# Rescheduling the self-attention row-maximum units 6 and 7, the key-score and value phases, and the first-layer filler matmuls across the trip boundary

A Trainium2 kernel in raw Bass, reviewed for correctness before it was run.

## The reference

~~~python
import numpy as np
import jax
import jax.numpy as jnp
def _softmax(x, axis=-1):
    return jax.nn.softmax(x, axis=axis)
def _gelu(x):
    return jax.nn.gelu(x, approximate=True)
def _silu(x):
    return jax.nn.silu(x)
def _sigmoid(x):
    return jax.nn.sigmoid(x)
def _layernorm(x, axis=-1, eps=1e-05):
    m = jnp.mean(x, axis=axis, keepdims=True)
    v = jnp.var(x, axis=axis, keepdims=True)
    return (x - m) / jnp.sqrt(v + eps)
def _scatter_add(tgt, idx, src, axis=0):
    return tgt.at[idx].add(src)
def _segment_sum(src, seg, n):
    return jax.ops.segment_sum(src, seg, n)
kernel_name = 'mk_decoder_postln_d1_seqx_r4_8e2ea2'
def setup_inputs(seed: int=0):
    np.random.seed(seed)
    _w = jnp.asarray
    def _rec_inputs():
        import jax
        import jax.numpy as jnp
        _rk = jax.random.key(seed)
        x = -0.0002928 + 1 * jax.random.normal(jax.random.fold_in(_rk, 1), (32, 256, 256), jnp.float32)
        _lenS = 256 - jax.random.randint(jax.random.fold_in(_rk, 7), (32,), 0, max(1, 256 // 4) + 1, jnp.int32)
        _lenS2 = 77 - jax.random.randint(jax.random.fold_in(_rk, 8), (32,), 0, max(1, 77 // 4) + 1, jnp.int32)
        _ctx_1024P = jax.random.normal(jax.random.fold_in(_rk, 11), (32, 16, 256), jnp.float32)
        _ctx_1024c = jax.random.dirichlet(jax.random.fold_in(_rk, 511), 0.3 * jnp.ones((16,), jnp.float32), (32, 77))
        _ctx_1024t = jnp.einsum('bsk,bkd->bsd', _ctx_1024c, _ctx_1024P)
        _ctx_1024t = _ctx_1024t * jax.lax.rsqrt(jnp.mean(jnp.square(_ctx_1024t)) + 1e-12) * 0.953939
        ctx_1024 = 4.13588e-05 + 0.999923 * (_ctx_1024t + 0.3 * jax.random.normal(jax.random.fold_in(_rk, 611), (32, 77, 256), jnp.float32))
        return (x, ctx_1024)
    x, ctx_1024 = _rec_inputs()
    def _L0_attn_setup():
        import jax, jax.numpy as jnp
        import numpy as np
        N_HEADS = 16
        key = jax.random.key(seed)
        k1, k2, k3 = jax.random.split(key, 3)
        B, S, D = (2, 512, 256)
        x = jax.random.normal(k1, (B, S, D), dtype=jnp.float32)
        w_qkv = jax.random.normal(k2, (D, 3 * D), dtype=jnp.float32) * 0.02
        b_qkv = jnp.zeros((3 * D,), dtype=jnp.float32)
        w_proj = jax.random.normal(k3, (D, D), dtype=jnp.float32) * 0.02
        b_proj = jnp.zeros((D,), dtype=jnp.float32)
        return {'x': x, 'w_qkv': w_qkv, 'b_qkv': b_qkv, 'w_proj': w_proj, 'b_proj': b_proj}
    _L0_attn_all = _L0_attn_setup()
    _L0_attn_in = {k: v for k, v in _L0_attn_all.items() if k in ('w_qkv', 'b_qkv', 'w_proj', 'b_proj')}
    del _L0_attn_all
    def _L0_xattn_setup():
        import jax, jax.numpy as jnp
        import numpy as np
        HIDDEN = 256
        HEADS = 16
        HEAD_DIM = 64
        key = jax.random.key(seed)
        ks = jax.random.split(key, 7)
        B, Q, K = (2, 512, 1024)
        s = 1.0 / np.sqrt(HIDDEN)
        return {'query': jax.random.normal(ks[0], (B, Q, HIDDEN), dtype=jnp.float32), 'key': jax.random.normal(ks[1], (B, K, HIDDEN), dtype=jnp.float32), 'value': jax.random.normal(ks[2], (B, K, HIDDEN), dtype=jnp.float32), 'w_q': jax.random.normal(ks[3], (HIDDEN, HEADS * HEAD_DIM), dtype=jnp.float32) * s, 'w_k': jax.random.normal(ks[4], (HIDDEN, HEADS * HEAD_DIM), dtype=jnp.float32) * s, 'w_v': jax.random.normal(ks[5], (HIDDEN, HEADS * HEAD_DIM), dtype=jnp.float32) * s, 'w_o': jax.random.normal(ks[6], (HEADS * HEAD_DIM, HIDDEN), dtype=jnp.float32) * s}
    _L0_xattn_all = _L0_xattn_setup()
    _L0_xattn_in = {k: v for k, v in _L0_xattn_all.items() if k in ('w_q', 'w_k', 'w_v', 'w_o')}
    del _L0_xattn_all
    def _L0_ffn_setup():
        import jax, jax.numpy as jnp
        import numpy as np
        import math
        D_IN = 256
        FEATURES = (1024, 1024, 256)
        BATCH, SEQ = (8, 512)
        def _conn_dense(kernel_bool, x):
            w = jnp.where(kernel_bool, jnp.float32(1.0), jnp.float32(-1.0))
            return x @ w
        key = jax.random.key(seed)
        kx, kk0, kk1, kk2 = jax.random.split(key, 4)
        x = jax.random.normal(kx, (BATCH, SEQ, D_IN), dtype=jnp.float32)
        k0 = jax.random.randint(kk0, (2 * D_IN, FEATURES[0]), 0, 2).astype(jnp.bool_)
        k1 = jax.random.randint(kk1, (FEATURES[0], FEATURES[1]), 0, 2).astype(jnp.bool_)
        k2 = jax.random.randint(kk2, (FEATURES[1], FEATURES[2]), 0, 2).astype(jnp.bool_)
        s0 = jnp.asarray(1.0 / math.sqrt(2 * D_IN), dtype=jnp.float32)
        s1 = jnp.asarray(1.0 / math.sqrt(FEATURES[0]), dtype=jnp.float32)
        s2 = jnp.asarray(1.0 / math.sqrt(FEATURES[1]), dtype=jnp.float32)
        return {'x': x, 'k0': k0, 'k1': k1, 'k2': k2, 's0': s0, 's1': s1, 's2': s2}
    _L0_ffn_all = _L0_ffn_setup()
    _L0_ffn_in = {k: v for k, v in _L0_ffn_all.items() if k in ('k0', 'k1', 'k2', 's0', 's1', 's2')}
    del _L0_ffn_all
    return {'x': x, 'ctx_1024': ctx_1024, 'L0_attn_w_qkv': _L0_attn_in['w_qkv'], 'L0_attn_b_qkv': _L0_attn_in['b_qkv'], 'L0_attn_w_proj': _L0_attn_in['w_proj'], 'L0_attn_b_proj': _L0_attn_in['b_proj'], 'L0_xattn_w_q': _L0_xattn_in['w_q'], 'L0_xattn_w_k': _L0_xattn_in['w_k'], 'L0_xattn_w_v': _L0_xattn_in['w_v'], 'L0_xattn_w_o': _L0_xattn_in['w_o'], 'L0_ffn_k0': _L0_ffn_in['k0'], 'L0_ffn_k1': _L0_ffn_in['k1'], 'L0_ffn_k2': _L0_ffn_in['k2'], 'L0_ffn_s0': _L0_ffn_in['s0'], 'L0_ffn_s1': _L0_ffn_in['s1'], 'L0_ffn_s2': _L0_ffn_in['s2']}
def reference(x, ctx_1024, L0_attn_w_qkv, L0_attn_b_qkv, L0_attn_w_proj, L0_attn_b_proj, L0_xattn_w_q, L0_xattn_w_k, L0_xattn_w_v, L0_xattn_w_o, L0_ffn_k0, L0_ffn_k1, L0_ffn_k2, L0_ffn_s0, L0_ffn_s1, L0_ffn_s2):
    import jax
    import jax.numpy as jnp
    def _L0_attn_ref(x, w_qkv, b_qkv, w_proj, b_proj):
        import jax, jax.numpy as jnp
        import numpy as np
        N_HEADS = 16
        B, S, D = x.shape
        H = N_HEADS
        hd = D // H
        scale = 1.0 / jnp.sqrt(jnp.asarray(hd, dtype=x.dtype))
        qkv = x @ w_qkv + b_qkv
        q, k, v = jnp.split(qkv, 3, axis=-1)
        q = q.reshape(B, S, H, hd).transpose(0, 2, 1, 3)
        k = k.reshape(B, S, H, hd).transpose(0, 2, 1, 3)
        v = v.reshape(B, S, H, hd).transpose(0, 2, 1, 3)
        scores = jnp.einsum('bhqd,bhkd->bhqk', q, k) * scale
        causal = jnp.tril(jnp.ones((S, S), dtype=bool))
        scores = jnp.where(causal, scores, -jnp.inf)
        attn = jax.nn.softmax(scores, axis=-1)
        out = jnp.einsum('bhqk,bhkd->bhqd', attn, v)
        out = out.transpose(0, 2, 1, 3).reshape(B, S, D)
        return out @ w_proj + b_proj
    def _L0_xattn_ref(query, key, value, w_q, w_k, w_v, w_o):
        import jax, jax.numpy as jnp
        import numpy as np
        HIDDEN = 256
        HEADS = 16
        HEAD_DIM = 64
        B, Q, _ = query.shape
        Kl = key.shape[1]
        scale = HEAD_DIM ** (-0.5)
        q = (query @ w_q).reshape(B, Q, HEADS, HEAD_DIM).transpose(0, 2, 1, 3)
        k = (key @ w_k).reshape(B, Kl, HEADS, HEAD_DIM).transpose(0, 2, 1, 3)
        v = (value @ w_v).reshape(B, Kl, HEADS, HEAD_DIM).transpose(0, 2, 1, 3)
        scores = jnp.einsum('bhqd,bhkd->bhqk', q, k) * scale
        attn = jax.nn.softmax(scores, axis=-1)
        out = jnp.einsum('bhqk,bhkd->bhqd', attn, v)
        out = out.transpose(0, 2, 1, 3).reshape(B, Q, HEADS * HEAD_DIM)
        return out @ w_o
    def _L0_ffn_ref(x, k0, k1, k2, s0, s1, s2):
        import jax, jax.numpy as jnp
        import numpy as np
        import math
        D_IN = 256
        FEATURES = (1024, 1024, 256)
        BATCH, SEQ = (8, 512)
        def _conn_dense(kernel_bool, x):
            w = jnp.where(kernel_bool, jnp.float32(1.0), jnp.float32(-1.0))
            return x @ w
        h = jnp.concatenate([x, -x], axis=-1)
        h = s0 * _conn_dense(k0, h)
        h = jax.nn.relu(h) * 2
        h = s1 * _conn_dense(k1, h)
        h = jax.nn.relu(h) * 2
        h = s2 * _conn_dense(k2, h)
        return h
    x = _layernorm(x + _L0_attn_ref(x, L0_attn_w_qkv, L0_attn_b_qkv, L0_attn_w_proj, L0_attn_b_proj), axis=-1)
    x = _layernorm(x + _L0_xattn_ref(x, ctx_1024, ctx_1024, L0_xattn_w_q, L0_xattn_w_k, L0_xattn_w_v, L0_xattn_w_o), axis=-1)
    x = _layernorm(x + _L0_ffn_ref(x, L0_ffn_k0, L0_ffn_k1, L0_ffn_k2, L0_ffn_s0, L0_ffn_s1, L0_ffn_s2), axis=-1)
    return x
_drawn_inputs = setup_inputs
def setup_inputs(seed=0):
    import zlib
    import numpy as np
    out = dict(_drawn_inputs(seed))
    spreads = {'L0_attn_b_qkv': (0.0, 0.341), 'L0_attn_b_proj': (0.0, 0.1)}
    factors = {'L0_attn_w_qkv': 4.793}
    for name, (base, spread) in spreads.items():
        noise = np.random.default_rng([zlib.crc32(name.encode()), seed]).standard_normal(out[name].shape)
        drawn = base * np.exp(spread * noise) if base else spread * noise
        out[name] = jnp.asarray(drawn.astype(out[name].dtype))
    for name, factor in factors.items():
        out[name] = (out[name] * factor).astype(out[name].dtype)
    return out
~~~

## The kernel before

This version passed the check below.

Parts that the change does not touch are left out, as marked.

~~~python
from contextlib import ExitStack
import concourse.bass as bass
from concourse import mybir
F32 = mybir.dt.float32
F32R = mybir.dt.float32r
F16 = mybir.dt.float16
BF16 = mybir.dt.bfloat16
U8 = mybir.dt.uint8
ALU = mybir.AluOpType
ACT = mybir.ActivationFunctionType
AX_X = mybir.AxisListType.X
P = 128
MASKED = -1e30
LOWEST = -3e38
EPS = 1e-5
def nth(i, per, k):
    return i * per + k
def decoder_layer(nc, x, ctx, w_qkv, b_qkv, w_proj, b_proj, w_q, w_k, w_v, w_o, k0, k1, k2, s0, s1, s2, out):
    B, S, D = x.shape
    SK = ctx.shape[1]
    H = 16
    HD = D // H
    XD = w_q.shape[1] // H
    F = k1.shape[0]
    KD = D // P
    TB = S // P
    NP = H // 2
    KX = w_q.shape[1] // P
    KF = F // P
    R1_SCALE = 1.0 / 16
    CT = 112
    GROUPS = (4, 4, 4, 4, 3, 3)
    TILE0 = tuple(sum(GROUPS[:n]) for n in range(len(GROUPS)))
    NG = len(GROUPS)
    N_CONST = 11
    HG = H // 2
    GROUP_ROWS = HG * SK
    VT = -(-GROUP_ROWS // P)
    LAST_ROWS = GROUP_ROWS - (VT - 1) * P
    assert sum(GROUPS) * CT == B * SK
    SELF_SCALE = float(HD) ** -0.5
    CROSS_SCALE = float(XD) ** -0.5
    ROW_M = 3 * HD
    with ExitStack() as stack:
        def sb(name, shape, dt):
            return stack.enter_context(nc.sbuf_tensor(name, shape, dt))
        def sem(name):
            return stack.enter_context(nc.semaphore(name))
# ... lines 49 to 80 left out
        with ExitStack() as first:
            def sb1(name, shape, dt):
                return first.enter_context(nc.sbuf_tensor(name, shape, dt))
            stage = sb1("stage", [P, KD * H * XD], F32)
            c_in = [sb1(f"c_in{n}", [CT, 4, D], F32) for n in range(2)]
            with ExitStack() as loaded:
                wk, wv, wo = (loaded.enter_context(nc.sbuf_tensor(name, [P, KD * H * XD], F32)) for name in ("wk", "wv", "wo"))
# ... lines 88 to 111 left out
        with ExitStack() as loaded:
            vo = loaded.enter_context(nc.sbuf_tensor("vo", [P, 2 * VT, D], F32))
# ... lines 114 to 134 left out
        ps = stack.enter_context(nc.psum_tensor("ps", [P, 8, 512], F32))
# ... lines 136 to 164 left out
        a_x1t, a_q2, a_e2, a_p2t, a_vo, a_r0, a_r1, a_y3 = (
            sem("a_" + n) for n in "x1t q2 e2 p2t vo r0 r1 y3".split())
        d_xt, d_qk, d_v, d_x2t, d_mx, d_rc, d_on, d_ol, d_y1, d_x1, d_x1t = (
            sem("d_" + n) for n in "xt qk v x2t mx rc on ol y1 x1 x1t".split())
        d_m2, d_b2, d_s2, d_i2, d_p2t, d_y2, d_x2, d_r0, d_r1, d_y3, d_out = (
# ... lines 170 to 179 left out
        k2_d = nc.dram_tensor("k2_scratch", [KX, P, B * SK], F32, kind="Internal").ap()
        vo_d = nc.dram_tensor("vo_scratch", [2, B * SK, HG * D], F32, kind="Internal").ap()
        vo_rows = vo_d.rearrange("g t (h d) -> g (t h) d", h=HG)
        zero_d = nc.dram_tensor("zero_scratch", [2, NP, S], F32, kind="Internal").ap()
# ... lines 184 to 190 left out
        def qkv_pieces(dst):
            pieces = [(stage_qkv[:, :, 2 * D:], dst[:, :, 2 * D:])]
            for kk in range(KD):
                for m in range(2 * KD):
                    src = stage_qkv[:, kk, (m // 2) * D:(m // 2 + 1) * D].rearrange("p (n e d) -> p e d n", e=2, d=HD)
                    pieces.append((src[:, m % 2], dst[:, kk, m * P:(m + 1) * P].rearrange("p (d n) -> p d n", n=NP)))
            return pieces
        def first_part(w, c):
            if w.shape[1] == KX:
                return w[:, 0:2, :] if c == 0 else w[:, 2:, :]
            return w[:, :, 0:2 * P] if c == 0 else w[:, :, 2 * P:]
        CONTEXT_WEIGHTS = ((wv, wv_h, wv_l), (wk, wk_h, wk_l), (wo, wo_h, wo_l))
        def split_pieces(job, part):
            if job == 3:
                return qkv_pieces((wqkv_h, wqkv_l)[part]) + [(stage_p, (wp_h, wp_l)[part][:])]
            return [(stage_q, (wq_h, wq_l)[part][:])]
        SPLIT_SCALE = {3: 1.0, 4: CROSS_SCALE}
        def tile_at(g, n):
            return n if g == 0 else (VT + 1 + n if n < VT - 1 else VT)
        def tile_rows(n):
            return P if n < VT - 1 else LAST_ROWS
        def unit_probs(t):
            h = 2 * (t % 4)
            return p2[:, :, t // 4, :, h:h + 2].rearrange("p b k e -> p b e k")
        def self_bank(n):
            return 6 if n > 2 and n % 2 else 2
        VO_CHUNKS = ((P, 0, VT - 1), (LAST_ROWS, VT - 1, VT + 1), (P, VT + 1, 2 * VT))
        P2T_UNITS = ((0, 1), (2, 3), (4,))
        @block.sync
        def _(sp):
            def load_ctx(g):
                if g >= 2:
                    sp.wait_ge(pe_ct, g - 1)
                n = GROUPS[g]
                rows = ctx_rows[TILE0[g] * CT:(TILE0[g] + n) * CT, :]
                sp.dma_start(c_in[g % 2][:, 0:n, :], rows.rearrange("(a p) d -> p a d", p=CT))\
                  .then_inc(c_loaded[g % 2], 16)
            def save_keys(g, j):
                k = KX * g + j
                n = GROUPS[g] * CT
                sp.wait_ge(a_k2, k + 1)
                sp.dma_start(k2_d[j, :, TILE0[g] * CT:TILE0[g] * CT + n], k_out[k % 4][:, 0:n])\
                  .then_inc(k_saved[k % 4], 16)
            def save_value_outputs(g, j):
# ... lines 235 to 243 left out
            for c in range(2):
                for n, w in enumerate((w_v, w_k)):
                    sp.dma_start(first_part(CONTEXT_WEIGHTS[n][0], c),
                                 first_part(w.rearrange("(k p) n -> p k n", p=P), c)).then_inc(w_in[n][c], 16)
                rows = slice(0, 2 * P) if c == 0 else slice(2 * P, KX * P)
                sp.dma_start(first_part(wo, c), w_o[rows, :].rearrange("(k p) n -> p k n", p=P))\
                  .then_inc(w_in[2][c], 16)
# ... lines 251 to 310 left out
            def head_stacks(j):
# ... lines 312 to 317 left out
                for e in range(2):
                    r = 64 * e + 2 * HD
                    sp.dma_start(q_st[r:r + HD, :, :].bitcast(F32), qk_l[:, e, :].bitcast(F32)).then_inc(q_stacked, 16)
                sp.wait_ge(a_qk, nth(j, 4, 4))
                for e in range(2):
                    for r in (64 * e, 64 * e + 2 * HD):
                        sp.dma_start(k_bd[r:r + HD, :, e, :].bitcast(F32), qk_h[:, KD + e, :].bitcast(F32)).then_inc(k_stacked, 16)
                sp.wait_ge(d_qk, nth(j, 4, 4))
                for e in range(2):
                    r = 64 * e + HD
                    sp.dma_start(k_bd[r:r + HD, :, e, :].bitcast(F32), qk_l[:, KD + e, :].bitcast(F32)).then_inc(k_stacked, 16)
            def stack_max(j, half):
                sp.wait_ge(a_nm, nth(j, 2, half + 1))
                sp.wait_ge(q_stacked, nth(j, 112, 112))
                for e in range(2):
                    sp.dma_start(q_st[64 * e + ROW_M:64 * e + ROW_M + 1, 4 * half:4 * half + 4, :].bitcast(F32),
                                 neg_max[e::2, half, :].bitcast(F32)).then_inc(max_stacked[half], 16)
            def attention(i, g, first=False, more=True):
                stack_max(i, 1)
                if not first:
                    sp.wait_ge(pe_s2, nth(i, KX, 0))
                load_keys(i)
                if not first:
                    sp.wait_ge(pe_o2, nth(i, 1, 0))
                load_value_outputs(i)
                if more:
                    load(i + 1)
                for m in range(KD):
                    sp.wait_ge(a_o, nth(i, 2, m + 1))
                    sp.dma_start(s_c[:, m, :], o_raw[1::2, 2 * m:2 * m + 2, :]).then_inc(s_packed[m], 16)
                    sp.dma_start(o_c[:, m, :], o_raw[0::2, 2 * m:2 * m + 2, :]).then_inc(o_packed[m], 16)
                if more:
                    head_stacks(i + 1)
                if g is not None:
                    store(g)
                if more:
                    stack_max(i + 1, 0)
            def store(f):
                sp.wait_ge(d_out, nth(f, 2, 2))
                sp.dma_start(out_rows[bass.ds(f * S, S), :].rearrange("(b p) d -> p b d", p=P), y3[:])\
                  .then_inc(stored, 16)
            head_stacks(0)
            stack_max(0, 0)
            attention(0, None, first=True)
            attention(1, None)
            with sp.Fori(2, B - 1) as i:
                attention(i, i - 2)
# ... lines 365 to 369 left out
        def _(pool):
# ... lines 371 to 414 left out
            def inverse_deviation(n, i):
                pool.wait_ge(d_ag[n], nth(i, 2, 2))
                pool.sem_inc(passed_pool, 1)
                pool.tensor_scalar(var_eps[:, n, :], mv[:, n, :, 1], EPS, None, ALU.add).then_inc(g_ve[n], 1)
                pool.wait_ge(g_ve[n], nth(i, 1, 1))
                pool.tensor_tensor(rstd[:, n, :], var_eps[:, n, :], minus_half[:], ALU.pow).then_inc(g_rs[n], 1)
# ... lines 421 to 429 left out
        def _(act):
# ... lines 431 to 434 left out
            def split_high(job):
                act.wait_ge(w_in[job], 48 if job == 3 else 16)
                for src, dst in split_pieces(job, 0):
                    last = act.activation(dst, src, ACT.Copy, scale=SPLIT_SCALE[job])
# ... lines 439 to 500 left out
            def value_outputs_high(i, n):
                if n == 0:
                    act.wait_ge(vo_loaded, nth(i, 64, 64))
                rows, n0, n1 = VO_CHUNKS[n]
                act.activation(vo_h[0:rows, n0:n1, :], vo[0:rows, n0:n1, :], ACT.Copy).then_inc(a_vo, 1)
            def self_probs(i, n):
                act.wait_ge(pe_st, nth(i, NP, n + 1))
                if n >= 4:
                    act.wait_ge(pe_pv, nth(i, 4, n // 2 - 1))
                b = 4 + 2 * (n % 2)
                act.activation(pr[:, n % 4, :, :], ps[:, b:b + 2, P:512], ACT.Exp, scale=SELF_SCALE).then_inc(a_p, 1)
            def self_output(i, m):
                act.wait_ge(pe_pv, nth(i, 4, 2 * m + 2))
                act.activation(o_raw[:, 2 * m:2 * m + 2, :], ps[:, 2 + m, :], ACT.Copy).then_inc(a_o, 1)
            def self_output_high(i, m):
                act.wait_ge(d_on, nth(i, 2, m + 1))
                act.activation(o_h[:, m, :], o_c[:, m, :], ACT.Copy).then_inc(a_oh, 1)
            def attention(i, first, f, first_f=False, more=True):
                self_probs(i, 0)
                negated_max(i, 1)
                for n in range(1, 5):
                    self_probs(i, n)
                if not first:
                    transposed_x2(f)
                self_probs(i, 5)
                self_output(i, 0)
                self_probs(i, 6)
                if not first:
                    relu(0, r0_h, pe_z0, a_r0, f, 0)
                self_probs(i, 7)
                if more:
                    transposed_x(i + 1)
                self_output(i, 1)
                if not first:
                    relu(1, r0_h, pe_z0, a_r0, f, 1)
                self_output_high(i, 0)
                if not first:
                    relu(0, r0_h, pe_z0, a_r0, f, 2)
                if more:
                    queries_keys(i + 1, 0)
                if not first:
                    relu(1, r0_h, pe_z0, a_r0, f, 3)
                if more:
                    queries_keys(i + 1, 1)
                self_output_high(i, 1)
                for n in range(3):
                    value_outputs_high(i, n)
                if not first:
                    relu(0, r1_h, pe_z1, a_r1, f, 0)
                act.wait_ge(pe_x1t, nth(i, 1, 1))
                act.activation(xt_h[:], ps[:, 3, :], ACT.Copy).then_inc(a_x1t, 1)
                if not first:
                    relu(1, r1_h, pe_z1, a_r1, f, 1)
                cross_queries(i, 0)
# ... lines 555 to 568 left out
                for c in range(3):
                    cross_probs(i, 1, c)
                if not first:
                    residual(f, first_f)
                    relu(0, r1_h, pe_z1, a_r1, f, 2)
# ... lines 574 to 618 left out
        def _(dve):
# ... lines 620 to 675 left out
            def self_max(i, n):
                dve.wait_ge(pe_sq, nth(i, NP, n + 1))
                bank = self_bank(n)
                for e in range(2):
                    h = 2 * n + e
                    for b in range(TB):
                        k = 2 * h + b
                        width = (b + 1) * P
                        if not (isinstance(i, int) and i == 0 and k < 4):
                            dve.wait_ge(d_mx, nth(i, 2 * H, k - 3))
                        dve.sem_inc(passed_dve, 1)
                        dve.tensor_tensor_reduce(out=junk[:, e, b * P:b * P + width],
                                                 in0=ps[:, bank + b, e * width:(e + 1) * width],
                                                 in1=causal[:, (1 - b) * P:], scale=1.0, scalar=LOWEST,
                                                 op0=ALU.add, op1=ALU.max, accum_out=row_max[:, b, h:h + 1])\
                           .then_inc(d_mx, 1)
            def transposed_x(j):
                dve.wait_ge(a_xt, nth(j, 1, 1))
# ... lines 694 to 722 left out
                                  ps[:, 4 + t % 2, 0:4 * SK].rearrange("p (b e k) -> p b e k", b=TB, e=2),
                                  top.unsqueeze(3).to_broadcast([P, TB, 2, SK]), ALU.subtract).then_inc(d_b2, 1)
            def cross_sum(i, t):
                dve.wait_ge(a_e2, nth(i, KX, t + 1))
                dve.tensor_reduce(sum2[:, t, :].rearrange("p (b e) -> p b e", b=TB), unit_probs(t),
                                  AX_X, ALU.add).then_inc(d_s2, 1)
            def cross_inverse(i, t):
                dve.wait_ge(d_s2, nth(i, KX, t + 1))
                dve.reciprocal(inv2[:, t, :], sum2[:, t, :]).then_inc(d_i2, 1)
            def cross_probs_low(i, g, c):
                dve.wait_ge(a_p2t, nth(i, 6, 3 * g + c + 1))
                tiles = P2T_UNITS[c]
                rows, n0 = tile_rows(tiles[0]), tile_at(g, tiles[0])
                dve.tensor_tensor(p2t_l[0:rows, n0:n0 + len(tiles), :].rearrange("p a b -> p (a b)"),
                                  ps[0:rows, 2 + (3 * g + c) % 2, 0:len(tiles) * S],
                                  p2t_h[0:rows, n0:n0 + len(tiles), :].rearrange("p a b -> p (a b)").bitcast(F32),
                                  ALU.subtract).then_inc(d_p2t, 1)
            def attention(i, first, f, g, more=True):
                if g is not None:
                    ffn_sum(g, 0)
                if not first:
                    transposed_x2(f)
                if g is not None:
                    ffn_sum(g, 1)
                    layer_norm_stats(2, y3, g)
                if not first:
                    relu_low(0, r0_h, r0_l, a_r0, d_r0, f, 0)
                self_output(i, 0)
                if more:
                    transposed_x(i + 1)
                if not first:
                    relu_low(1, r0_h, r0_l, a_r0, d_r0, f, 1)
                self_output_low(i, 0)
                if not first:
                    relu_low(0, r0_h, r0_l, a_r0, d_r0, f, 2)
                self_output(i, 1)
                if not first:
                    relu_low(1, r0_h, r0_l, a_r0, d_r0, f, 3)
                self_output_low(i, 1)
# ... lines 762 to 769 left out
                layer_norm_stats(0, x1, i)
                if not first:
                    relu_low(0, r1_h, r1_l, a_r1, d_r1, f, 0)
                layer_norm_apply(0, x1, x1, d_x1, i)
                dve.wait_ge(a_x1t, nth(i, 1, 1))
                dve.tensor_tensor(xt_l[:].rearrange("p a b -> p (a b)"), ps[:, 3, :],
                                  xt_h[:].rearrange("p a b -> p (a b)").bitcast(F32), ALU.subtract).then_inc(d_x1t, 1)
                if not first:
                    relu_low(1, r1_h, r1_l, a_r1, d_r1, f, 1)
                if g is not None:
                    ffn_norm(g)
                cross_max(i, 0)
# ... lines 782 to 787 left out
                for t in range(2, KX):
# ... lines 789 to 791 left out
                    cross_sum(i, t - 1)
                    if t == 4 and more:
                        self_max(i + 1, 1)
                    if t == KX - 2:
                        cross_probs_low(i, 0, 0)
                cross_inverse(i, KX - 2)
                cross_probs_low(i, 0, 1)
                cross_sum(i, KX - 1)
                cross_inverse(i, KX - 1)
                cross_probs_low(i, 0, 2)
                for c in range(3):
                    cross_probs_low(i, 1, c)
                if more:
                    self_max(i + 1, 2)
                if not first:
                    dve.wait_ge(a_y3, nth(f, 1, 1))
                dve.wait_ge(pe_o2, nth(i, 1, 1))
                dve.tensor_tensor(x2[:], ps[:, 6:8, 0:D], x1[:], ALU.add).then_inc(d_y2, 1)
                if more:
                    self_max(i + 1, 3)
                dve.wait_ge(d_y2, nth(i, 1, 1))
                layer_norm_stats(1, x2, i)
                if more:
                    self_max(i + 1, 4)
                    self_max(i + 1, 5)
                layer_norm_apply(1, x2, x2, d_x2, i)
                if more:
                    self_max(i + 1, 6)
                if not first:
                    relu_low(0, r1_h, r1_l, a_r1, d_r1, f, 2)
                if more:
                    self_max(i + 1, 7)
                if not first:
                    relu_low(1, r1_h, r1_l, a_r1, d_r1, f, 3)
            def transposed_x2(f):
                dve.wait_ge(a_x2t, nth(f, 1, 1))
                dve.tensor_tensor(x2t_l[:].rearrange("p a b -> p (a b)"), ps[:, 0, :],
                                  x2t_h[:].rearrange("p a b -> p (a b)"), ALU.subtract).then_inc(d_x2t, 1)
            def ffn_sum(f, b):
                dve.wait_ge(a_y3, nth(f, 1, 1))
                dve.wait_ge(pe_z2, nth(f, 2, b + 1))
                dve.scalar_tensor_tensor(y3[:, b, :], ps[:, b, 0:D], ffn_coef[:, 3:4], y3[:, b, :],
                                         ALU.mult, ALU.add).then_inc(d_y3, 1)
            def ffn_norm(f):
                layer_norm_apply(2, y3, y3, d_out, f)
            def coefficients():
                dve.wait_ge(small_in, 16 * 10)
                dve.tensor_scalar(tmp2[:], scal[:, 0:2], 0.0, None, ALU.is_lt).then_inc(coef, 1)
                dve.wait_ge(coef, 1)
                dve.scalar_tensor_tensor(sgn[:], scal[:, 0:2], 0.0, tmp2[:], ALU.is_gt, ALU.subtract).then_inc(coef, 1)
                dve.wait_ge(coef, 2)
                dve.tensor_scalar(ffn_coef[:, 0:1], sgn[:, 0:1], 2.0, None, ALU.mult).then_inc(coef, 1)
                dve.tensor_scalar(ffn_coef[:, 1:2], sgn[:, 1:2], 2.0 * R1_SCALE, None, ALU.mult).then_inc(coef, 1)
                dve.tensor_scalar(ffn_coef[:, 2:3], sgn[:, 1:2], -R1_SCALE, None, ALU.mult).then_inc(coef, 1)
                dve.tensor_tensor(tmp2[:], scal[:, 0:2], sgn[:], ALU.mult).then_inc(coef, 1)
                dve.wait_ge(coef, 6)
                dve.scalar_tensor_tensor(ffn_coef[:, 3:4], tmp2[:, 0:1], tmp2[:, 1:2], scal[:, 2:3],
                                         ALU.mult, ALU.mult).then_inc(coef, 1)
                dve.wait_ge(coef, 7)
                dve.tensor_scalar(ffn_coef[:, 3:4], ffn_coef[:, 3:4], 4.0 / R1_SCALE, None, ALU.mult).then_inc(coef, 1)
                dve.wait_ge(coef, 8)
            def binary_weights(n):
                dve.wait_ge(kb_in[n], 16 * (2 - n))
                if n == 0:
                    dve.tensor_tensor(w0[:], kb0[:, 0:KD, :], kb0[:, KD:2 * KD, :], ALU.subtract).then_inc(w_bin, 1)
                    dve.tensor_scalar(w2[:], kb2, 2.0, -1.0, ALU.mult, ALU.add).then_inc(w_bin, 1)
                else:
                    for c in range(2):
                        dve.tensor_scalar(w1[:, c * KF // 2:(c + 1) * KF // 2, :], kb1[:, c * KF // 2:(c + 1) * KF // 2, :],
                                          ffn_coef[:, 1:2], ffn_coef[:, 2:3], ALU.mult, ALU.add).then_inc(w_bin, 1)
                    dve.wait_ge(w_bin, 4)
                    dve.tensor_scalar(w0[:], w0[:], ffn_coef[:, 0:1], None, ALU.mult).then_inc(w_bin, 1)
            context_weights_low(0, 0)
            ctx_low(0)
            context_weights_low(1, 0)
            context_weights_low(2, 0)
            for g in range(NG):
                for j in range(KX):
# ... lines 870 to 872 left out
                    elif g:
                        value_outputs_out(g - 1, KX - 1)
                    if j == 1 and g + 1 < NG:
                        ctx_low(g + 1)
                    if g == 0 and j == 0:
# ... lines 878 to 913 left out
        def _(pe):
# ... lines 915 to 925 left out
            def context_keys(g, m):
                k = KX * g + m
                n = GROUPS[g] * CT
                if g == 0:
                    pe.wait_ge(w_low[1], 1 if m < 2 else 2)
                if k >= 1:
                    pe.wait_ge(a_k2, k)
# ... lines 933 to 937 left out
            def context_values(g, m):
                k = KX * g + m
                n = GROUPS[g] * CT
                if g == 0:
                    pe.wait_ge(w_low[0], 1 if m < 2 else 2)
                if k >= 1:
                    pe.wait_ge(d_v2, k)
# ... lines 945 to 949 left out
            def value_outputs(g, m):
                k = KX * g + m
                pe.wait_ge(d_v2, k + 1)
                if g == 0:
                    pe.wait_ge(w_low[2], 1 if m < 2 else 2)
                for c, read in enumerate((a_vp, d_vp)):
                    if k >= 1:
# ... lines 957 to 965 left out
            def transposes(src, bank, i, done):
# ... lines 967 to 970 left out
                last.then_inc(done, 1)
            def weights_by_tokens(dst, w_h, w_l, cols, a_h, a_l, low_ready=None):
                for n, (w, a) in enumerate(((w_h, a_h), (w_l, a_h), (w_h, a_l))):
                    if n == 2 and low_ready:
# ... lines 975 to 979 left out
            def tokens_by_weights(dst, a_h, a_l, b, w_h, w_l, cols):
                rows = slice(b * P, (b + 1) * P)
                for n, (a, w) in enumerate(((a_h, w_h), (a_h, w_l), (a_l, w_h))):
                    for kk in range(KD):
                        last = pe.matmul(dst, a[:, kk, rows], w[:, kk, cols], start=kk == 0 and n == 0,
                                         stop=kk == KD - 1 and n == 2)
                return last
            def layer0(f, m):
                u = m // 2
                if m == 0:
                    pe.wait_ge(a_x2t, nth(f, 1, 1))
                    pe.wait_ge(d_x2t, nth(f, 1, 1))
                if m >= 4 and m % 2 == 0:
                    pe.wait_ge(d_r0, nth(f, 4, u - 1))
                for half, x2t in enumerate((x2t_h, x2t_l)):
                    for kk in range(KD):
                        last = pe.matmul(ps[:, u % 2, (m % 2) * S:(m % 2 + 1) * S], w0[:, kk, m * P:(m + 1) * P],
                                         x2t[:, kk, :], start=half == 0 and kk == 0, stop=half == 1 and kk == KD - 1)
                if m % 2:
                    last.then_inc(pe_z0, 1)
            def layer1(f, q):
# ... lines 1001 to 1004 left out
                if q == 8:
                    pe.wait_ge(d_r0, nth(f, 4, 4))
                if q % 8 == 0 and u >= 2:
                    pe.wait_ge(d_r1, nth(f, 4, u - 1))
                for kk in (2 * part, 2 * part + 1):
# ... lines 1010 to 1014 left out
            def layer2(f, b, blocks=range(KF)):
                if b == 0 and blocks[0] == 0:
                    pe.wait_ge(d_r1, nth(f, 4, 4))
                rows = slice(b * P, (b + 1) * P)
                for kk in blocks:
                    pe.matmul(ps[:, b, 0:D], r1_h[:, kk, rows], w2[:, kk, :], start=kk == 0, stop=False)
                    last = pe.matmul(ps[:, b, 0:D], r1_l[:, kk, rows], w2[:, kk, :], start=False, stop=kk == KF - 1)
                if kk == KF - 1:
                    last.then_inc(pe_z2, 1)
            def transposed_x2(f):
                pe.wait_ge(d_x2, nth(f, 2, 2))
                transposes(x2, 0, f, pe_x2t)
            def scores_by_query(i, n, after_cross=True):
                if n == 1:
                    pe.wait_ge(d_mx, nth(i, 2 * H, 4))
                if n == 3 and after_cross:
                    pe.wait_ge(d_y2, nth(i, 1, 0))
                if n == 2 and not after_cross:
                    pe.wait_ge(d_mx, nth(i, 2 * H, 8))
                if n >= 4:
                    pe.wait_ge(d_mx, nth(i, 2 * H, 4 * (n - 1)))
                bank = self_bank(n)
                pe.matmul(ps[:, bank, 0:2 * P], q_st[:, n, 0:P], k_bd[:, n, :, 0:P], start=True, stop=True)
                pe.matmul(ps[:, bank + 1, :], q_st[:, n, P:S], k_bd[:, n, :, :], start=True, stop=True)\
                  .then_inc(pe_sq, 1)
            def scores_by_key(i, n):
                if n % 4 == 0:
                    pe.wait_ge(max_stacked[n // 4], nth(i, 32, 32))
                if n >= 2:
                    pe.wait_ge(a_p, nth(i, NP, n - 1))
                for e in range(2):
                    for kb in (1, 0):
                        last = pe.matmul(ps[:, 4 + 2 * (n % 2) + e, (1 - kb) * S:(2 - kb) * S],
                                         k_bd[:, n, e, kb * P:(kb + 1) * P], q_st[:, n, :], start=True, stop=True)
                last.then_inc(pe_st, 1)
            def values(i, g):
                pe.wait_ge(g_p, nth(i, NP, 2 * g + 2))
                if g == 0:
                    pe.wait_ge(a_nm, nth(i, 2, 2))
# ... lines 1054 to 1074 left out
            def transposed_max(j, half):
                pe.wait_ge(d_mx, nth(j, 2 * H, H * (half + 1)))
                dst = (ps[0:H // 2, 5, S:2 * S], ps[0:H // 2, 2, 0:S])[half]
                for b in range(TB):
                    last = pe.transpose(dst[:, b * P:(b + 1) * P], row_max[:, b, 8 * half:8 * half + 8], ident[:])
                last.then_inc(pe_mt, 1)
            def cross_queries(i, u):
                if u >= 2:
                    pe.wait_ge(a_q2, nth(i, 4, u - 1))
                for t in (2 * u, 2 * u + 1):
                    last = weights_by_tokens(ps[:, 6 + u % 2, (t % 2) * S:(t % 2 + 1) * S], wq_h, wq_l,
                                             slice(t * P, (t + 1) * P), xt_h, xt_l,
                                             (d_x1t, nth(i, 1, 1)) if t == 0 else None)
                last.then_inc(pe_q2, 1)
            def cross_scores(i, t):
# ... lines 1090 to 1097 left out
            def cross_transposes(i, g, c, more=True):
                unit = 3 * g + c
                if c == 0:
                    pe.wait_ge(g_p2, nth(i, KX, 4 * g + 4))
                if unit == 0 and more:
                    pe.wait_ge(d_mx, nth(i + 1, 2 * H, 8))
                if unit >= 2:
                    pe.wait_ge(a_p2t, nth(i, 6, unit - 1))
# ... lines 1106 to 1113 left out
            def cross_output(i, g, c):
# ... lines 1115 to 1120 left out
                for n in P2T_UNITS[c]:
                    rows, at = tile_rows(n), tile_at(g, n)
                    for k, (p, w) in enumerate(((p2t_h, vo_h), (p2t_h, vo_l), (p2t_l, vo_h))):
                        for b in range(TB):
                            last = pe.matmul(ps[:, 6 + b, 0:D], p[0:rows, at, b * P:(b + 1) * P], w[0:rows, at, :],
                                             start=g == 0 and n == 0 and k == 0, stop=g == 1 and n == VT - 1 and k == 2)
                if g == 1 and c == 2:
                    last.then_inc(pe_o2, 1)
            def layer1_until(f, q0, q1):
                if f is not None:
                    for q in range(q0, q1):
                        layer1(f, q)
            Z_PJ, Z_LN, Z_XT = 4, 13, 16
            def attention(i, f, g, more=True):
                def filler2(part):
                    if g is not None:
                        layer2(g, part // 2, range(4 * (part % 2), 4 * (part % 2) + 4))
                def filler0(m):
                    if f is not None:
                        layer0(f, m)
                if f is not None:
                    pe.wait_ge(d_y2, nth(f, 1, 1))
                scores_by_key(i, 0)
                transposed_max(i, 1)
                scores_by_key(i, 1)
                filler2(0)
                scores_by_key(i, 2)
                filler2(1)
                scores_by_key(i, 3)
                values(i, 0)
                filler2(2)
                scores_by_key(i, 4)
                if f is not None:
                    if g is not None:
                        pe.wait_ge(d_y3, nth(g, 2, 1))
                    transposed_x2(f)
                scores_by_key(i, 5)
                filler2(3)
                values(i, 1)
                filler0(0)
                scores_by_key(i, 6)
                filler0(1)
                scores_by_key(i, 7)
                values(i, 2)
                if more:
                    pe.wait_ge(a_p, nth(i, NP, NP - 1))
                    transposed_inputs(i + 1)
                if g is not None:
                    pe.wait_ge(d_y3, nth(g, 2, 2))
                filler0(2)
                filler0(3)
                values(i, 3)
                filler0(4)
                filler0(5)
                if more:
                    pe.wait_ge(a_xt, nth(i + 1, 1, 1))
# ... lines 1177 to 1180 left out
                if more:
                    queries_keys(i + 1, 1)
                    self_values(i + 1)
                layer1_until(f, 0, Z_PJ)
                pe.wait_ge(a_oh, nth(i, 2, 2))
                pe.wait_ge(d_ol, nth(i, 2, 2))
                for b in range(TB):
                    last = tokens_by_weights(ps[:, 4, b * D:(b + 1) * D], o_h, o_l, b, wp_h, wp_l, slice(0, D))
                last.then_inc(pe_pj, 1)
                layer1_until(f, Z_PJ, Z_LN)
                pe.wait_ge(d_x1, nth(i, 2, 2))
                transposes(x1, 3, i, pe_x1t)
                layer1_until(f, Z_LN, Z_XT)
                pe.wait_ge(a_x1t, nth(i, 1, 1))
                pe.wait_ge(k2_loaded, nth(i, 32, 32))
# ... lines 1196 to 1203 left out
                if more:
                    pe.wait_ge(q_stacked, nth(i + 1, 112, 112))
                    pe.wait_ge(k_stacked, nth(i + 1, 96, 96))
                    scores_by_query(i + 1, 0)
                cross_scores(i, 2)
                cross_scores(i, 3)
                cross_queries(i, 3)
                cross_scores(i, 4)
                if more:
                    scores_by_query(i + 1, 1)
                cross_scores(i, 5)
                layer1_until(f, 16, 18)
                cross_scores(i, 6)
                layer1_until(f, 18, 20)
                cross_scores(i, 7)
                cross_transposes(i, 0, 0, more)
                cross_transposes(i, 0, 1)
                layer1_until(f, 20, 22)
                cross_output(i, 0, 0)
                cross_transposes(i, 0, 2)
                cross_output(i, 0, 1)
                cross_output(i, 0, 2)
                layer1_until(f, 22, 24)
                cross_transposes(i, 1, 0)
                cross_transposes(i, 1, 1)
                layer1_until(f, 24, 26)
                cross_output(i, 1, 0)
                cross_transposes(i, 1, 2)
                cross_output(i, 1, 1)
                cross_output(i, 1, 2)
                if more:
                    scores_by_query(i + 1, 2)
                layer1_until(f, 26, 27)
                if more:
                    scores_by_query(i + 1, 3)
                layer1_until(f, 27, 28)
                if more:
                    scores_by_query(i + 1, 4)
                layer1_until(f, 28, 29)
                if more:
                    scores_by_query(i + 1, 5)
                layer1_until(f, 29, 30)
                if more:
                    transposed_max(i + 1, 0)
                layer1_until(f, 30, 31)
                if more:
                    scores_by_query(i + 1, 6)
                layer1_until(f, 31, 32)
                if more:
                    scores_by_query(i + 1, 7)
            ctx_transposes(0)
            for g in range(NG):
                pe.wait_ge(a_ct, g + 1)
                pe.wait_ge(d_ct, g + 1)
                for j in range(KX):
                    context_values(g, j)
                    if j:
                        value_outputs(g, j - 1)
                    elif g:
                        value_outputs(g - 1, KX - 1)
                    context_keys(g, j)
                    if j == 1 and g + 1 < NG:
                        ctx_transposes(g + 1)
            value_outputs(NG - 1, KX - 1)
            pe.wait_ge(const_pool, N_CONST)
            transposed_inputs(0)
            pe.wait_ge(w_low[3], 1)
            pe.wait_ge(a_xt, 1)
            pe.wait_ge(d_xt, 1)
# ... lines 1273 to 1277 left out
            for n in range(NP):
                scores_by_query(0, n, after_cross=False)
            transposed_max(0, 0)
            pe.wait_ge(w_low[4], 1)
            pe.wait_ge(w_bin, 5)
            attention(0, None, None)
            attention(1, 0, None)
            with pe.Fori(2, B - 1) as i:
                attention(i, i - 1, i - 2)
# ... lines 1287 to 1292 left out
            for m in range(KF):
                layer0(B - 1, m)
            layer1_until(B - 1, 0, 4 * KF)
            for b in range(TB):
                layer2(B - 1, b)
_INS = ["x", "ctx_1024", "L0_attn_w_qkv", "L0_attn_b_qkv", "L0_attn_w_proj", "L0_attn_b_proj", "L0_xattn_w_q",
        "L0_xattn_w_k", "L0_xattn_w_v", "L0_xattn_w_o", "L0_ffn_k0", "L0_ffn_k1", "L0_ffn_k2", "L0_ffn_s0",
        "L0_ffn_s1", "L0_ffn_s2"]
def kernel(**inputs):
# ... lines 1302 to 1307 left out
    for name in _INS:
        a = _np.ascontiguousarray(inputs[name])
        arrays[f"in_{name}"] = a
        args.append(nc.dram_tensor(f"in_{name}", a.shape, _mybir.dt.from_np(a.dtype), kind="ExternalInput").ap())
    shape = tuple(inputs["x"].shape)
    args.append(nc.dram_tensor("out_0", shape, _mybir.dt.float32, kind="ExternalOutput").ap())
# ... lines 1314 to 1317 left out
~~~

## The change

The change shortens the tail of each trip by letting the last causal row-maximum work run into the start of the next trip, where the tensor engine already has independent key scores to compute. Query-score unit 7 moves from banks 6/7 to banks 2/3, so key scores of pair 1 need only units 0 to 5 to be finished. ScalarE takes four probability units before the second negated maximum, the sync queue issues its prefetches before the second max stacking, and the feed-forward filler matmuls are redistributed around the new waits.

~~~diff
--- before.py
+++ after.py
@@ -212,9 +212,9 @@
         def unit_probs(t):
             h = 2 * (t % 4)
             return p2[:, :, t // 4, :, h:h + 2].rearrange("p b k e -> p b e k")
         def self_bank(n):
-            return 6 if n > 2 and n % 2 else 2
+            return 6 if n in (3, 5) else 2
         VO_CHUNKS = ((P, 0, VT - 1), (LAST_ROWS, VT - 1, VT + 1), (P, VT + 1, 2 * VT))
         P2T_UNITS = ((0, 1), (2, 3), (4,))
         @block.sync
         def _(sp):
@@ -332,17 +332,17 @@
                 for e in range(2):
                     sp.dma_start(q_st[64 * e + ROW_M:64 * e + ROW_M + 1, 4 * half:4 * half + 4, :].bitcast(F32),
                                  neg_max[e::2, half, :].bitcast(F32)).then_inc(max_stacked[half], 16)
             def attention(i, g, first=False, more=True):
-                stack_max(i, 1)
                 if not first:
                     sp.wait_ge(pe_s2, nth(i, KX, 0))
                 load_keys(i)
                 if not first:
                     sp.wait_ge(pe_o2, nth(i, 1, 0))
                 load_value_outputs(i)
                 if more:
                     load(i + 1)
+                stack_max(i, 1)
                 for m in range(KD):
                     sp.wait_ge(a_o, nth(i, 2, m + 1))
                     sp.dma_start(s_c[:, m, :], o_raw[1::2, 2 * m:2 * m + 2, :]).then_inc(s_packed[m], 16)
                     sp.dma_start(o_c[:, m, :], o_raw[0::2, 2 * m:2 * m + 2, :]).then_inc(o_packed[m], 16)
@@ -515,12 +515,12 @@
             def self_output_high(i, m):
                 act.wait_ge(d_on, nth(i, 2, m + 1))
                 act.activation(o_h[:, m, :], o_c[:, m, :], ACT.Copy).then_inc(a_oh, 1)
             def attention(i, first, f, first_f=False, more=True):
-                self_probs(i, 0)
+                for n in range(4):
+                    self_probs(i, n)
                 negated_max(i, 1)
-                for n in range(1, 5):
-                    self_probs(i, n)
+                self_probs(i, 4)
                 if not first:
                     transposed_x2(f)
                 self_probs(i, 5)
                 self_output(i, 0)
@@ -737,8 +737,11 @@
                                   ps[0:rows, 2 + (3 * g + c) % 2, 0:len(tiles) * S],
                                   p2t_h[0:rows, n0:n0 + len(tiles), :].rearrange("p a b -> p (a b)").bitcast(F32),
                                   ALU.subtract).then_inc(d_p2t, 1)
             def attention(i, first, f, g, more=True):
+                if not first:
+                    self_max(i, 6)
+                    self_max(i, 7)
                 if g is not None:
                     ffn_sum(g, 0)
                 if not first:
                     transposed_x2(f)
@@ -812,16 +815,13 @@
                 dve.wait_ge(d_y2, nth(i, 1, 1))
                 layer_norm_stats(1, x2, i)
                 if more:
                     self_max(i + 1, 4)
+                layer_norm_apply(1, x2, x2, d_x2, i)
+                if not first:
+                    relu_low(0, r1_h, r1_l, a_r1, d_r1, f, 2)
+                if more:
                     self_max(i + 1, 5)
-                layer_norm_apply(1, x2, x2, d_x2, i)
-                if more:
-                    self_max(i + 1, 6)
-                if not first:
-                    relu_low(0, r1_h, r1_l, a_r1, d_r1, f, 2)
-                if more:
-                    self_max(i + 1, 7)
                 if not first:
                     relu_low(1, r1_h, r1_l, a_r1, d_r1, f, 3)
             def transposed_x2(f):
                 dve.wait_ge(a_x2t, nth(f, 1, 1))
@@ -1031,9 +1031,9 @@
                     pe.wait_ge(d_y2, nth(i, 1, 0))
                 if n == 2 and not after_cross:
                     pe.wait_ge(d_mx, nth(i, 2 * H, 8))
                 if n >= 4:
-                    pe.wait_ge(d_mx, nth(i, 2 * H, 4 * (n - 1)))
+                    pe.wait_ge(d_mx, nth(i, 2 * H, 4 * n if n == 7 else 4 * (n - 1)))
                 bank = self_bank(n)
                 pe.matmul(ps[:, bank, 0:2 * P], q_st[:, n, 0:P], k_bd[:, n, :, 0:P], start=True, stop=True)
                 pe.matmul(ps[:, bank + 1, :], q_st[:, n, P:S], k_bd[:, n, :, :], start=True, stop=True)\
                   .then_inc(pe_sq, 1)
@@ -1140,23 +1140,27 @@
                         layer0(f, m)
                 if f is not None:
                     pe.wait_ge(d_y2, nth(f, 1, 1))
                 scores_by_key(i, 0)
-                transposed_max(i, 1)
+                if f is not None:
+                    pe.wait_ge(d_mx, nth(i, 2 * H, 24))
                 scores_by_key(i, 1)
                 filler2(0)
+                if f is not None:
+                    scores_by_query(i, 7)
                 scores_by_key(i, 2)
                 filler2(1)
                 scores_by_key(i, 3)
+                transposed_max(i, 1)
+                filler2(2)
                 values(i, 0)
-                filler2(2)
-                scores_by_key(i, 4)
+                filler2(3)
                 if f is not None:
                     if g is not None:
                         pe.wait_ge(d_y3, nth(g, 2, 1))
                     transposed_x2(f)
+                scores_by_key(i, 4)
                 scores_by_key(i, 5)
-                filler2(3)
                 values(i, 1)
                 filler0(0)
                 scores_by_key(i, 6)
                 filler0(1)
@@ -1244,14 +1248,15 @@
                     scores_by_query(i + 1, 5)
                 layer1_until(f, 29, 30)
                 if more:
                     transposed_max(i + 1, 0)
-                layer1_until(f, 30, 31)
+                layer1_until(f, 30, 32)
                 if more:
                     scores_by_query(i + 1, 6)
-                layer1_until(f, 31, 32)
+                layer1_until(f, 25, 28)
                 if more:
                     scores_by_query(i + 1, 7)
+                layer1_until(f, 28, 32)
             ctx_transposes(0)
             for g in range(NG):
                 pe.wait_ge(a_ct, g + 1)
                 pe.wait_ge(d_ct, g + 1)
~~~

## The check

The check is the build for the chip, then a run in the instruction-level simulator with its race detector on. The run must end, and the outputs must be finite and agree with the reference within bounds. The ways it can end:

A. it passes
B. a data race: two accesses to the same memory (SBUF, PSUM or DRAM) that nothing orders, a PSUM bank conflict among them
C. a semaphore race: a wait that different increments can meet, or an increment or clear that is not ordered with a wait and can change what the wait sees
D. deadlock or hang: instructions wait on each other for ever, whether the build finds the cycle, the simulator stops, or the run times out
E. NaN or inf turns up in an output or on the way
F. wrong values: finite, but they differ from the reference by more than the check allows
G. a read of memory that was never written or still holds another tile's data, or an access out of bounds
H. the build refuses the kernel: no space, an operand or instruction that the hardware rules do not allow, or a check of the builder such as low-precision accumulation
I. the chip stops the program with an error

## The review, before the run

**Unit 7, banks 2/3 (least trust).** `self_bank` now gives 6 only for n in (3, 5), so units 6 and 7 both use banks 2 and 3. The new wait `4 * n if n == 7` is 28, so unit 6 has been read before unit 7 overwrites it. That is correct for one issue of unit 7 per trip.

Unit 7 is now issued twice. The tail of `attention` still has `if more: scores_by_query(i + 1, 7)`, and the head gained `if f is not None: scores_by_query(i, 7)`.

Numbers for i = 1:
- The preamble leaves `pe_sq` at 8, and the tail of trip 0 issues units 0..7 for trip 1, reaching 16.
- DVE starts trip 1 with `self_max(i, 6)` and `self_max(i, 7)`. The latter waits for `pe_sq` >= 16, reads banks 2 and 3, and raises `d_mx` from 60 to 64.
- PE enters trip 1 and waits for `d_y2` >= 1, `max_stacked[0]` and `d_mx` >= 56. It issues key pairs 0 and 1, then unit 7 again, waiting only for `d_mx` >= 60.

Nothing orders that second write of banks 2/3 with the four DVE reads. PE has not seen `d_mx` 61..64, and DVE asked only for 16, not 17. `max_stacked[0]` depends on `d_mx` 48 and orders nothing later. The rewritten values are the same, but the accesses are unordered. On the chip, the Trainium skill's PSUM page says overlapping accesses by two engines to one bank and quadrant are an error.

**`pe_sq` counts.** There are nine increments in a trip against `nth(i, NP, n + 1)`, which assumes eight. After the duplicate, `pe_sq` is 17, so `self_max(2, 0)`, which waits for 17, can pass before its scores are written. The drift grows by one each trip.

**`layer1`, bank 1.** Blocks up to 30 run as before, then `layer1_until(f, 30, 32)` finishes all 32. Then `layer1_until(f, 25, 28)` and `layer1_until(f, 28, 32)` run blocks 25..31 again. Unit 3 has been signalled through `pe_z1`, and ScalarE and VectorE read bank 1 for `relu`/`relu_low` unit 3 while PE writes it. Between the passes PE waits only for `d_mx` 20 through unit 6, which precedes that `relu_low`. Repeated blocks would also presumably raise `pe_z1` once too often. This comes at the end of trip 1, after the unit 7 conflict.

**Row-maximum order.** DVE runs units 0..5 in trip i and 6, 7 in trip i+1. Trip 0 skips the head units; the preamble, which issues all eight scores, presumably reduces them. Safe.

**Banks 6/7.** `pe.wait_ge(d_mx, nth(i, 2 * H, 24))` covers unit 5 before key pair 1. In trip 0 the preamble's wait for 28 covers it. Safe.

**`transposed_max(i, 1)`.** It waits for all 32 counts before writing bank 2, and `values(i, 0)` waits for `a_nm`. Safe for a single unit 7.

**ScalarE order.** Units 0..3 need key pairs 0..3, which PE issues before `transposed_max(i, 1)`. Unit 4 waits for the first value group, which does not depend on `max_stacked[1]`. No cycle.

**Tail liveness.** Unit 7 waits for `d_mx` 28, behind `relu_low` unit 3. That needs block 31, already issued by `layer1_until(f, 30, 32)`. No cycle.

**Sync queue.** `stack_max(i, 1)` now follows `load(i + 1)`. The hidden waits in `load` could depend on later key pairs, which leaves a small hang risk.

**Feed-forward head.** `filler2(0)` and `filler2(1)` finish layer-2 block 0 before the `d_y3` wait and `transposed_x2`. Safe.

**Shapes and dtypes.** No new operand forms. Build refusal is unlikely.

Chances: A 2%, B 83%, C 4%, D 5%, E 1%, F 3%, G 1%, H 1%, I 0%.
Forecast: B.

## The result

The version failed with a data race.

~~~text
PsumBankConflict: PSUM bank conflict (core 0): DVE READ(ps) and the earlier PE WRITE(ps) both use PSUM bank 2, partitions 0-31, and nothing orders them: the earlier instruction is PE instruction #2027 and engine DVE is only synchronized with PE instructions through #2018. Two engines may not access one 2048-byte PSUM bank within the same 32-partition quadrant at the same time, reads included and whether or not their bytes overlap (here partitions 0-127 on PE and 0-127 on DVE): the bank is one single-ported RAM per partition and the hardware does not arbitrate. On trn2 the NEFF runs to completion and NRT reports TRAINIUM_NC_ERROR_TYPE_PSUM_COLLISION (NRT_EXEC_COMPLETED_WITH_ERR, code 1004), a colliding read can return corrupted data and a colliding Activation or DVE write is mostly dropped; measured for every pairing of a PE write, an Activation read or write and a DVE read or write in one block, clean across quadrants and across banks. Order the two with a semaphore wait, or put them on different banks. (neuron-cc's scheduler fences such pairs, in a pass concourse does not run; Tile serializes the accesses to each PSUM bank.)
Prior Instruction I-5948 :  PE Matmult wait:S[d_mx]>=60 out=[dt.float32@ps_set+1024:[[4096, 128], [1, 256]]] in=[dt.float32r@k_bd_set+3584:[[4096, 128], [256, 2], [1, 128]], dt.float32r@q_st_set+1792:[[2048, 128], [1, 128]]] start_tensor_calc=True stop_tensor_calc=True tile_size=(128, 128) tile_position=(0, 0) 
Current Instruction I-2630 : DVE TENSOR_TENSOR_REDUCE_ADD_MAX out=[dt.bfloat16@junk_set:[[768, 128], [1, 128]], dt.float32@row_max_set+14:[[32, 128], [1, 1]]] in=[dt.float32@ps_set+1024:[[4096, 128], [1, 128]], dt.bfloat16@causal_set+128:[[256, 128], [1, 128]], -300000000000000000000000000000000000000, 1] isa_opcode=174 verify=True op_name=TENSOR_TENSOR_REDUCE_ADD_MAX rd1_en=True subdim=0 shape=CustomDveShape.TTSS imm2=0.0 row=1 perf_max=0 stateful=False 
~~~

## The repair

A later version passed the same check. Against the failing version:

~~~diff
--- before.py
+++ after.py
@@ -1246,22 +1246,18 @@
                 layer1_until(f, 28, 29)
                 if more:
                     scores_by_query(i + 1, 5)
                 layer1_until(f, 29, 30)
                 if more:
                     transposed_max(i + 1, 0)
                 layer1_until(f, 30, 32)
                 if more:
                     scores_by_query(i + 1, 6)
-                layer1_until(f, 25, 28)
-                if more:
-                    scores_by_query(i + 1, 7)
-                layer1_until(f, 28, 32)
             ctx_transposes(0)
             for g in range(NG):
                 pe.wait_ge(a_ct, g + 1)
                 pe.wait_ge(d_ct, g + 1)
                 for j in range(KX):
                     context_values(g, j)
                     if j:
                         value_outputs(g, j - 1)
                     elif g:
~~~

## Why

**The lines.** The change issues query-score unit 7 at the head of `attention`:

`if f is not None: scores_by_query(i, 7)`

It also keeps `if more: scores_by_query(i + 1, 7)` at the tail. For index i = 1 the unit is therefore written twice, by the tail of trip 0 and by the head of trip 1. VectorE reduces it once, in `self_max(i, 7)` at the head of its trip 1.

**Identifying the two instructions.** The PE instruction reads `q_st_set+1792` and `k_bd_set+3584`, which are 7 x 256 and 7 x 512, so it is unit 7. It writes `ps_set+1024`, which is bank 2, with 256 columns, so it is the first of the unit's two matmuls. Its wait, `S[d_mx]>=60`, is `nth(1, 32, 28)`, so the index is 1. The DVE instruction writes `row_max_set+14`, so h is 14 and b is 0: the first reduce of `self_max(1, 7)`.

**Which copy.** Both copies carry the wait for 60, so the PE numbers have to decide:
- The preamble brings `pe_sq` to 8, and the tail of trip 0 brings it to 16 with unit 7's second matmul.
- `self_max(1, 7)` waits for `nth(1, 8, 8)` = 16, so it is synchronized with PE up to that matmul.
- PE then issues four matmuls of `scores_by_key(1, 0)` and four of `scores_by_key(1, 1)`. `filler2(0)` emits nothing, since `g` is None. The first matmul of the head copy is the ninth after the tail copy.
- The message gives #2018 as the last synchronized instruction and #2027 as the conflicting one, a distance of nine. This fits if each matmul counts as one instruction and the waits between add none. The printed matmul carries its wait itself, which agrees.

**Why nothing orders them.** The head copy's wait for 60 was already met when the tail copy passed the same wait. It says that unit 6 has been read, not that unit 7 has. PE asks for no `d_mx` in 61..64 before the second write, and DVE asks for 16, not 17.

**The repair.** Deleting `scores_by_query(i + 1, 7)` from the tail leaves a single issue of unit 7 per index. The tail of trip 0 then stops at `pe_sq` 15, and the head copy of trip 1 makes it 16, which is what `self_max(1, 7)` waits for. Before that write, the wait for 60 covers the reads of unit 6. After it, the next PE write into bank 2, in `transposed_max(i, 1)`, waits for `d_mx` 64. This is a cure: the extra write is gone and the remaining one is ordered on both sides. It also restores eight `pe_sq` increments per index. With the duplicate, the head copy would have raised `pe_sq` to 17, the value `self_max(2, 0)` waits for.

**The other deleted lines.** `layer1_until(f, 25, 28)` and `layer1_until(f, 28, 32)` repeat blocks that the earlier `layer1_until` calls, the last of them `layer1_until(f, 30, 32)`, had already issued. They play no part in this message, because in the tail of trip 0 `f` is None and they emit nothing. In later trips they would reissue finished accumulation blocks. What that alone does was not run, and most of `layer1`'s body is left out. The repair does not touch the `self_bank` change, the sync-queue order or the ScalarE order, and the repaired version passes with them.

**Not settled.** The evidence does not show how the two accesses fell in time. It also does not show what the `pe_sq` drift or the repeated blocks would have done further on, since the run stopped first.

## On a chip

It can do harm on a chip: the Trainium skill's PSUM page states that a TensorE write and a VectorE access on the same bank and quadrant at once raise a collision error (status 1004) and that a colliding read mostly returns wrong data. Whether these two accesses would overlap in time on a given run is not shown.

## The review in hindsight

The review was right in both letter and place. The deciding step was "Unit 7 is now issued twice": it set the unchanged tail line beside the added head line. It then counted `pe_sq` to 16 and `d_mx` to 60, and found "Nothing orders that second write of banks 2/3 with the four DVE reads." The message shows that pair, with bank 2, unit 7 and the wait for 60.

The review also placed the repeated `layer1` blocks later than this conflict, at the end of trip 1. That agrees with `f` being None in the tail of trip 0.

It could have added one point that the code already shows. The tail copy carries the same wait for 60, so when PE reaches the head copy that wait is already met and holds nothing back.

## What to carry to other kernels

When work is moved across a trip boundary, list every call of it in the prologue, loop head and loop tail, and check that each index is issued exactly once. Then count the semaphore increments per trip against the stride its waits assume. A duplicate producer can be unordered with the consumer of the first copy: a consumer that waits for the first increment does not wait for the second, and a repeated wait on an old value is already met. Rewriting the same values does not excuse it, because two engines' accesses to one PSUM bank and quadrant must be ordered whatever the data.
